# A change to a kernel

A Trainium2 kernel in raw Bass. Each change is traced through the code before it is run; then its result is given, and at the end why.

## The inputs

From the reference program:

~~~python
kernel_name = 'mk_gnn_resnorm_d1_gnn_r8_63f9d4'
_drawn_inputs = setup_inputs
def setup_inputs(seed: int=0):
    np.random.seed(seed)
    _w = jnp.asarray
    def _rec_inputs():
        import jax
        import jax.numpy as jnp
        _gk = jax.random.key(seed)
        x = -0.000202 + 1 * jax.random.normal(jax.random.fold_in(_gk, 1), (6250, 128), jnp.float32)
        src = jax.random.randint(jax.random.fold_in(_gk, 2), (100000,), 0, 6250, jnp.int32)
        dst = jax.random.randint(jax.random.fold_in(_gk, 3), (100000,), 0, 6250, jnp.int32)
        _o = jnp.argsort(dst, stable=True)
        src = src[_o]
        dst = dst[_o]
        edge_attr_128 = -8.16379e-05 + 0.999858 * jax.random.normal(jax.random.fold_in(_gk, 12), (100000, 128), jnp.float32)
        return (x, src, dst, edge_attr_128)
    x, src, dst, edge_attr_128 = _rec_inputs()
    def _L0_gnn_setup():
        import jax, jax.numpy as jnp
        import numpy as np
        N_NODES = 6250
        N_EDGES = 100000
        D_IN = 128
        N_HEADS = 8
        D_OUT = 16
        key = jax.random.key(seed)
        ks = jax.random.split(key, 10)
        HD = N_HEADS * D_OUT
        nfeat = jax.random.normal(ks[0], (N_NODES, D_IN), dtype=jnp.float32)
        efeat = jax.random.normal(ks[1], (N_EDGES, D_IN), dtype=jnp.float32)
        src = jax.random.randint(ks[2], (N_EDGES,), 0, N_NODES, dtype=jnp.int32)
        dst = jax.random.randint(ks[3], (N_EDGES,), 0, N_NODES, dtype=jnp.int32)
        W_fc = jax.random.normal(ks[4], (D_IN, HD), dtype=jnp.float32) * 0.05
        attn_l = jax.random.normal(ks[5], (N_HEADS, D_OUT), dtype=jnp.float32) * 0.05
        attn_r = jax.random.normal(ks[6], (N_HEADS, D_OUT), dtype=jnp.float32) * 0.05
        bias = jnp.zeros((HD,), dtype=jnp.float32)
        W_e = jax.random.normal(ks[7], (D_IN, HD), dtype=jnp.float32) * 0.05
        b_e = jnp.zeros((HD,), dtype=jnp.float32)
        return {'nfeat': nfeat, 'efeat': efeat, 'src': src, 'dst': dst, 'W_fc': W_fc, 'attn_l': attn_l, 'attn_r': attn_r, 'bias': bias, 'W_e': W_e, 'b_e': b_e}
    _L0_gnn_all = _L0_gnn_setup()
    _L0_gnn_in = {k: v for k, v in _L0_gnn_all.items() if k in ('W_fc', 'attn_l', 'attn_r', 'bias', 'W_e', 'b_e')}
    del _L0_gnn_all
    return {'x': x, 'src': src, 'dst': dst, 'edge_attr_128': edge_attr_128, 'L0_gnn_W_fc': _L0_gnn_in['W_fc'], 'L0_gnn_attn_l': _L0_gnn_in['attn_l'], 'L0_gnn_attn_r': _L0_gnn_in['attn_r'], 'L0_gnn_bias': _L0_gnn_in['bias'], 'L0_gnn_W_e': _L0_gnn_in['W_e'], 'L0_gnn_b_e': _L0_gnn_in['b_e']}
def setup_inputs(seed=0):
    import zlib
    import numpy as np
    out = dict(_drawn_inputs(seed))
    spreads = {'L0_gnn_bias': (0.0, 0.1), 'L0_gnn_b_e': (0.0, 0.1)}
    factors = {'L0_gnn_attn_l': 3.013, 'L0_gnn_attn_r': 8.0}
    for name, (base, spread) in spreads.items():
        noise = np.random.default_rng([zlib.crc32(name.encode()), seed]).standard_normal(out[name].shape)
        drawn = base * np.exp(spread * noise) if base else spread * noise
        out[name] = jnp.asarray(drawn.astype(out[name].dtype))
    for name, factor in factors.items():
        out[name] = (out[name] * factor).astype(out[name].dtype)
    return out
~~~

## The kernel

This version passes the check below. Parts that the changes do not touch are left out, as marked.

~~~python
import numpy as np
import concourse.bass as bass
from concourse import mybir
from contextlib import ExitStack
F32 = mybir.dt.float32
I32 = mybir.dt.int32
BF16 = mybir.dt.bfloat16
ENG = mybir.EngineType
ALU = mybir.AluOpType
ACT = mybir.ActivationFunctionType
AX = mybir.AxisListType
P = 128
BIG = float(2.0 ** 100)
# ... lines 14 to 16 left out
SLOPE = 0.2
def top(v):
    return v.bitcast(BF16)[..., 1::2]
class Chain:
    def __init__(self, eng, sem, base):
        self.eng, self.sem, self.base, self.n = eng, sem, base, 0
    def done(self, ins):
        ins.then_inc(self.sem, 1)
        self.n += 1
    def after(self):
        self.eng.wait_ge(self.sem, self.base + self.n)
def gat_layer(nc, x, src, dst, ef, w_fc, attn_l, attn_r, bias, w_e, b_e, out):
    N, D = x.shape
    H, DH = attn_l.shape
    EPAD = src.shape[0]
    ET = EPAD // P
    NT = -(-N // P)
    TAIL = N - (NT - 1) * P
    MC = 16
    COLS = ET + NT + (-(ET + NT)) % MC
    NM = COLS // MC
    NB = -(-COLS // P)
    CP = NB * P
    KD = NT
    RING = 3
    Q = 4
    QC = MC // Q
    ONE, HF, EX, ROW = D, D + 1, 2 * D + 1, 2 * D + 1 + H
    RS = ROW + 1
# ... lines 46 to 54 left out
    with ExitStack() as ctx:
        def sb(name, shape, dt=F32):
            return ctx.enter_context(nc.sbuf_tensor(name, shape, dt))
        def sem(name):
            return ctx.enter_context(nc.semaphore(name))
# ... lines 60 to 62 left out
        acc = sb("acc", [P, (NT + 1) * RS])
        rows = sb("rows", [P, RING, MC, RS])
        S = sb("S", [P, RING, MC, P])
        Sb = sb("Sb", [P, RING, MC, P], BF16)
        ST = sb("ST", [P, MC, P], BF16)
        er_tab = sb("er_tab", [P, (NT + 1) * H])
        er_rest = sb("er_rest", [P, 2, (NT + 1) * H])
        er3 = sb("er3", [P, (NT + 1) * 3 * H], BF16)
        ident_b = sb("ident_b", [P, P], BF16)
        ident = sb("ident", [P, P])
        iota_row = sb("iota_row", [P, P])
        ones_row = sb("ones_row", [1, P])
        dlocT = sb("dlocT", [P, CP])
        lastT = sb("lastT", [P, CP])
        startT = sb("startT", [P, CP])
        srcT = sb("srcT", [P, CP], I32)
# ... lines 79 to 86 stand in the diff
        start_rep = sb("start_rep", [P, MC, H])
        el_now = sb("el_now", [P, MC, H])
        startS = sb("startS", [P, P])
        runmax = sb("runmax", [P, P])
        V = sb("V", [P, MC, 3, H + 1])
        absent = sb("absent", [P, MC])
        muH = sb("muH", [P, H, MC])
        kf_rep = sb("kf_rep", [P, H, MC])
        kb_rep = sb("kb_rep", [P, H, MC])
        upmax = sb("upmax", [P, P])
        MH3 = sb("MH3", [P, 3, H, MC])
        MH = MH3[:, 0, :, :]
        carry = sb("carry", [P, H])
        m_old = sb("m_old", [P, H])
        fz = sb("fz", [P, 2, H])
        fl = sb("fl", [P, 2, H])
        fd = sb("fd", [P, H])
        fac = sb("fac", [P, H])
        erS = sb("erS", [P, P])
        zz = sb("zz", [P, 2, P])
        zl = sb("zl", [P, 2, P])
        zd = sb("zd", [P, P])
# ... lines 109 to 134 left out
        kmrow_b = acc[0:1, 3 * CP:4 * CP]
# ... lines 136 to 141 left out
        t_i = sb("t_i", [P, NB], I32)
        k_i = sb("k_i", [P, NB], I32)
# ... lines 144 to 146 left out
        ps_main = [ps_pair[:, 0:BANK], ps_pair[:, BANK:2 * BANK]]
        ps_st = [bank("ps_st0"), bank("ps_st1")]
        ps_x = bank("ps_x")
        ps_f = bank("ps_f")
        ps_e = bank("ps_e")
# ... lines 152 to 158 stand in the diff
        s_xz = sem("s_xz")
        s_x = [sem("s_x0"), sem("s_x1")]
        s_xt, s_xtc, s_hf, s_hfc = sem("s_xt"), sem("s_xtc"), sem("s_hf"), sem("s_hfc")
        s_er = sem("s_er")
        s_tab = [sem("s_tab0"), sem("s_tab1")]
        s_pre = sem("s_pre")
        s_stb, s_stbc = sem("s_stb"), sem("s_stbc")
        s_ti, s_dg, s_sg, s_tk, s_tkr = sem("s_ti"), sem("s_dg"), sem("s_sg"), sem("s_tk"), sem("s_tkr")
        s_cols = sem("s_cols")
        s_tt, s_ttc = sem("s_tt"), sem("s_ttc")
        s_kmr, s_km, s_kmc = sem("s_kmr"), sem("s_km"), sem("s_kmc")
        s_init = sem("s_init")
# ... lines 171 to 184 stand in the diff
        s_sq, s_var, s_std, s_rt = sem("s_sq"), sem("s_var"), sem("s_std"), sem("s_rt")
        block = ctx.enter_context(nc.Block())
        def fin(n):
            return flat[:, n * EB * D:(n + 1) * EB * D].rearrange("p (k d) -> p k d", d=D)
        x_f, hf_f, es_f, o_f, t_f = fin(0), fin(1), fin(2), fin(3), fin(4)
        esT_f = fin(5)
        sm = flat[:, 6 * EB * D:6 * EB * D + 128]
        def small(n):
# ... lines 193 to 201 stand in the diff
            sp.dma_start(w_sb[:, 0:D], w_fc[:, :]).then_inc(s_w, 16)
            sp.dma_start(attn_b[:, 0, :], attn_l.rearrange("h d -> (h d)").partition_broadcast(P)).then_inc(s_w, 16)
            sp.dma_start(attn_b[:, 1, :], attn_r.rearrange("h d -> (h d)").partition_broadcast(P)).then_inc(s_w, 16)
            sp.dma_start(first_i[:, 0:ET], dst.rearrange("(a t e) -> a t e", a=1, e=P)[:, :, 0]).then_inc(s_first, 16)
            def load_x(c, h):
                sp.dma_start(xin[:, h, :, :],
                             x[bass.ds(c * (XC * P), XC * P), :].rearrange("(k p) d -> p k d", p=P)).then_inc(s_x[h], 16)
            def store_table(c, h):
                sp.wait_ge(s_er, (c + 1) * 2)
                sp.dma_start(node_table[bass.ds(c * (XC * P), XC * P), :].rearrange("(k p) w -> p k w", p=P),
# ... lines 212 to 232 left out
            sp.dma_start(ktab[:, :], tk_dram[1:2, :]).then_inc(s_tkr, 16)
            sp.wait_ge(s_tkr, 32)
            sp.wait_ge(s_init, 1)
            def load_ef(m, r, first):
                ts = columns(ENG.SP, ttab, m, MC, ET - 1)
                for q in range(Q):
                    if not first:
                        sp.wait_ge(s_mm, (m - RING) * MC + (q + 1) * QC)
                    for c in range(q * QC, (q + 1) * QC):
                        sp.dma_start(rows[:, r, c, 0:D], ef[bass.ds(ts[c] * P, P), :]).then_inc(s_ef[r], 16)
# ... lines 243 to 247 left out
            def load_fin(b, whole):
                for buf, table in ((x_f, x), (hf_f, node_table)):
# ... lines 250 to 252 left out
                    else:
                        sp.dma_start(buf[:, 0:EB - 1, :], table[b * EB * P:(NT - 1) * P, 0:D]
                                     .rearrange("(k p) d -> p k d", p=P)).then_inc(s_lx, 16)
                        sp.dma_start(buf[0:TAIL, EB - 1, :], table[(NT - 1) * P:N, 0:D]).then_inc(s_lx, 16)
            sp.wait_ge(s_fl, COLS + 1)
# ... lines 258 to 273 left out
        def _(pool):
            nc.gpsimd.memset(ident[:, :], 0.0).then_inc(s_id0, 1)
# ... lines 276 to 280 left out
            nc.gpsimd.iota(tile_i[:, :], [[1, CP]], base=0, channel_multiplier=0).then_inc(s_iota, 1)
            nc.gpsimd.iota(sid_i[:, :], [[P, NB]], base=0, channel_multiplier=1).then_inc(s_iota, 1)
            pool.wait_ge(s_ti, 1)
            for b in range(NB):
                for table, into, s in ((dst, dcol_i, s_dg), (src, scol_i, s_sg)):
                    nc.gpsimd.indirect_dma_start(
                        out=into[:, b, :], out_offset=None, in_=table.rearrange("(t e) -> t e", e=P),
                        in_offset=bass.IndirectOffsetOnAxis(ap=t_i[:, b:b + 1], axis=0)).then_inc(s, 16)
# ... lines 289 to 292 left out
            def gather(m, r, first):
                for q in range(Q):
                    if not first:
                        pool.wait_ge(s_mm, (m - RING) * MC + (q + 1) * QC)
                        pool.sem_inc(s_tick, 1)
                    if q == 0:
                        nc.gpsimd.tensor_copy(src_now[:, r, :], srcT[:, bass.ds(m * MC, MC)]).then_inc(s_idx, 1)
                        pool.wait_ge(s_idx, m + 1)
                        pool.sem_inc(s_tick, 1)
                    for c in range(q * QC, (q + 1) * QC):
                        nc.gpsimd.indirect_dma_start(
                            out=rows[:, r, c, HF:ROW], out_offset=None, in_=node_table[:, :],
                            in_offset=bass.IndirectOffsetOnAxis(ap=src_now[:, r, c:c + 1], axis=0)).then_inc(s_g[r], 16)
# ... lines 306 to 311 left out
        def _(pe):
# ... lines 313 to 315 left out
            def project(c, h, tiles):
                for a in range(tiles):
                    last = nc.tensor.transpose(ps_st[h][:, a * P:(a + 1) * P], xin[:, h, a, :], ident[:, :])
                    last.then_inc(s_xt, 1)
# ... lines 320 to 337 left out
            for b in range(NB):
                for table in (dloc, lastc, startc, scol):
                    if n >= 1:
                        pe.wait_ge(s_ttc, n)
                    nc.tensor.transpose(ps_t[:, 0:P], table[:, b, :], ident[:, :]).then_inc(s_tt, 1)
# ... lines 343 to 353 left out
            def exact(o, one_hot, parts):
                for s, part in enumerate(parts):
                    last = nc.tensor.matmul(o, one_hot, part, start=s == 0, stop=s == 2)
                return last
            def prepare(m, r):
                pe.wait_ge(s_S, m + 1)
                for h in range(2):
                    pe.wait_ge(s_st, m * 2 + h + 1)
                    for a in range(MC // 2):
                        last = nc.tensor.transpose(ps_st[h][:, :].bitcast(BF16)[:, a * P:(a + 1) * P],
                                                   Sb[:, r, h * (MC // 2) + a, :], ident_b[:, :])
                    last.then_inc(s_stp, 1)
                pe.wait_ge(s_st, m * 2 + 4)
                pe.wait_ge(s_ers, m + 1)
                pe.wait_ge(s_ern, m * MC + MC)
                for c in range(MC):
# ... lines 370 to 417 stand in the diff
                                             skip_group_check=True)
                            o = ps_main[0][:, 0:ROW]
                        else:
                            o = ps_pair[:, bass.ds(banks[c] * BANK, ROW)]
# ... lines 422 to 438 stand in the diff
                for a in range(EB):
                    nc.tensor.transpose(ps_st[a // 4][:, (a % 4) * P:(a % 4 + 1) * P], es_f[:, a, :],
                                        ident[:, :]).then_inc(s_est, 1)
                pe.wait_ge(s_estc, 2 * b + 2)
                for a in range(EB):
                    nc.tensor.matmul(ps_main[a // 4][:, (a % 4) * P:(a % 4 + 1) * P], esT_f[:, a, :], we_sb[:, :],
                                     start=True, stop=True).then_inc(s_he, 1)
            with pe.Fori(0, NEB) as b:
                edge_part(b)
        @block.scalar
        def _(act):
            def table_rows(c, h, tiles):
                act.wait_ge(s_xt, c * XC + tiles)
                nc.scalar.activation(xT[:, h, 0:tiles, :].rearrange("p k d -> p (k d)"),
                                     ps_st[h][:, 0:tiles * P], ACT.Copy).then_inc(s_xtc, 1)
# ... lines 454 to 458 left out
            for b in range(NB):
                for table in (dlocT, lastT, startT, srcT):
                    act.wait_ge(s_tt, n + 1)
                    nc.scalar.activation(table[:, b * P:(b + 1) * P], ps_t[:, 0:P], ACT.Copy).then_inc(s_ttc, 1)
                    n += 1
            half = CP // 2
            for a in range(3):
                for j in range(2):
                    n = a * 2 + j
                    act.wait_ge(s_km, n + 1)
                    nc.scalar.activation(kmask[:, a, j * half:(j + 1) * half], ps_main[n % 2][:, 0:half],
                                         ACT.Copy).then_inc(s_kmc, 1)
# ... lines 471 to 482 stand in the diff
            def stage_er(m):
# ... lines 484 to 516 stand in the diff
                    nc.scalar.activation(esT_f[:, 4 * a:4 * a + tiles, :].rearrange("p k d -> p (k d)"),
                                         ps_st[a][:, 0:tiles * P], ACT.Copy).then_inc(s_estc, 1)
                act.wait_ge(s_sq, b + 1)
                nc.scalar.activation(t_f[:, :, :], o_f[:, :, :], ACT.Square).then_inc(s_var, 1)
                act.wait_ge(s_std, b + 1)
                nc.scalar.activation(small(7), small(6), ACT.Sqrt).then_inc(s_rt, 1)
            with act.Fori(0, NEB) as b:
                last_stage(b)
        @block.vector
        def _(dve):
            pre = Chain(dve, s_pre, 0)
# ... lines 528 to 532 left out
            nc.vector.tensor_reduce(w_sb[:, D:WC].rearrange("p (a h) -> p a h", h=H),
                                    wa[:, :, :].rearrange("p a (h d) -> p a h d", d=DH),
                                    AX.X, ALU.add).then_inc(s_wcat, 1)
# ... lines 536 to 540 left out
            nc.vector.tensor_tensor(first_s[:, 0:ET], first_i[:, 0:ET], tile_i[:, 0:ET], ALU.add).then_inc(s_stb, 1)
# ... lines 542 to 544 left out
            def results(c, h, tiles):
                for g in range(-(-tiles // 2)):
# ... lines 547 to 550 left out
                    nc.vector.tensor_scalar(er_tab[:, bass.ds((c * XC + 2 * g) * H, k * H)]
                                            .rearrange("p (k h) -> p k h", h=H), v[:, :, TW:WC], 1.0, None,
                                            ALU.mult).then_inc(s_hfc, 1)
# ... lines 554 to 613 left out
            pre.done(nc.vector.tensor_scalar(kmrow[:, 2, 0:CP - 1], kmrow[:, 0, 1:CP], -BIG, None, ALU.mult))
# ... lines 615 to 617 left out
            by_macro = kmrow.rearrange("p a (m c) -> p a m c", c=MC)
            pre.done(nc.vector.memset(by_macro[:, 1, :, 0:1], -BIG))
            pre.done(nc.vector.memset(by_macro[:, 2, :, MC - 1:MC], -BIG))
            pre.after()
            dve.sem_inc(s_kmr, 1)
            k_mac = krow.rearrange("p (m c) -> p m c", c=MC)
            b_mac = kmrow_b.rearrange("p (m c) -> p m c", c=MC)
# ... lines 625 to 633 stand in the diff
            dve.wait_ge(s_tab[1], NXC // 2 * 16)
            pre.after()
            pre.done(nc.vector.memset(acc[:, :], 0.0))
            pre.done(nc.vector.memset(rows[:, :, :, ONE:ONE + 1], 1.0))
            pre.done(nc.vector.memset(carry[:, :], -BIG))
            pre.after()
            dve.sem_inc(s_init, 1)
            dve.sem_inc(s_fl, 1)
            dve.sem_inc(s_zd, 1)
            def masks(m):
                cols = bass.ds(m * MC, MC)
# ... lines 645 to 652 stand in the diff
                                        dlocT[:, cols].unsqueeze(2).to_broadcast([P, MC, P]),
                                        ALU.is_equal).then_inc(s_S, 1)
            def add_in(m, ks):
                def add(k, bank_):
                    a = acc[:, bass.ds(k * RS, ROW)]
                    return nc.vector.tensor_tensor(a, a, ps_main[bank_][:, 0:ROW], ALU.add)
                with dve.If(ks[MC - 1] - ks[0] < 2):
                    dve.wait_ge(s_mm, m * MC + MC)
                    add(ks[0], 0).then_inc(s_fl, MC // 2)
                    dve.wait_ge(s_fl, m * MC + (MC // 2 + 1))
                    add(ks[MC - 1], 1).then_inc(s_fl, MC // 2)
                with dve.Else():
                    for c in range(MC):
# ... lines 666 to 766 stand in the diff
                return v.unsqueeze(2).to_broadcast([P, EB, D])
            def batch(b, loaded):
                ep = Chain(dve, s_ep, b * EP)
                A = acc[:, bass.ds(b * (EB * RS), EB * RS)].rearrange("p (k w) -> p k w", w=RS)
                cnt = A[:, :, ONE:ONE + 1].rearrange("p k o -> p (k o)")
                ep.done(nc.vector.tensor_scalar(den_f, A[:, :, EX:ROW], DEN_FLOOR, None, ALU.max))
                ep.done(nc.vector.tensor_scalar(small(0), cnt, 1.0, None, ALU.max))
                ep.done(nc.vector.tensor_scalar(small(1), cnt, 1.0, None, ALU.add))
# ... lines 775 to 780 left out
                nc.vector.tensor_tensor(es_f, A[:, :, 0:D], rows_of(small(3)), ALU.mult).then_inc(s_es, 1)
# ... lines 782 to 803 left out
                nc.vector.tensor_tensor(o_f, o_f, rows_of(small(8)), ALU.add).then_inc(s_sq, 1)
# ... lines 805 to 807 left out
                nc.vector.tensor_scalar(small(6), small(5), 1.0 / D, LN_EPS, ALU.mult, ALU.add).then_inc(s_std, 1)
# ... lines 809 to 812 left out
                nc.vector.tensor_tensor(o_f, o_f, rows_of(small(8)), ALU.mult).then_inc(s_o, 1)
# ... lines 814 to 838 left out
~~~

## The check

Each version is built for the chip and then run in the instruction-level simulator with its race detector on. The run must end, and the outputs must be finite and agree with the reference within bounds. A version can fail by a data race, a semaphore race, a deadlock, NaN or inf, wrong values, a read of memory that it has not written, or a refusal by the build. The simulator fills memory that was never written with NaN and refuses most reads of bytes that still belong to an earlier tile.

## Change 1, to the kernel above

~~~diff
--- before.py
+++ after.py
@@ -79,8 +79,7 @@
         kmask = sb("kmask", [P, 3, CP])
         ktab = sb("ktab", [1, CP], I32)
         ttab = sb("ttab", [1, CP], I32)
-        btab = sb("btab", [1, CP], I32)
-        wtab = sb("wtab", [1, CP], I32)
+        btab = sb("btab", [1, CP // MC * (MC + 1)], I32)
         zeros_b = sb("zeros_b", [P, P], BF16)
         er_now = sb("er_now", [P, MC, 3 * H], BF16)
         src_now = sb("src_now", [P, RING, MC], I32)
@@ -152,7 +151,7 @@
         ps_t = bank("ps_t")
         el_t, start_t = ps_x[:, 0:P], ps_x[:, P:2 * P]
         run_e, mu = ps_f[:, 0:P], ps_f[:, P:P + MC * (H + 1)]
-        er_e, mx_e = ps_e[:, 0:P], ps_e[:, P:2 * P]
+        er_e, mx_e = ps_e[:, 0:P], ps_t[:, 0:P]
         s_id0, s_id, s_iota, s_one = sem("s_id0"), sem("s_id"), sem("s_iota"), sem("s_one")
         s_w, s_bias, s_first = sem("s_w"), sem("s_bias"), sem("s_first")
         s_wcat = sem("s_wcat")
@@ -171,14 +170,14 @@
         s_idx, s_tick = sem("s_idx"), sem("s_tick")
         s_g = [sem(f"s_g{r}") for r in range(RING)]
         s_ef = [sem(f"s_ef{r}") for r in range(RING)]
-        s_prep, s_S, s_Sf = sem("s_prep"), sem("s_S"), sem("s_Sf")
+        s_prep, s_srep, s_S, s_Sf = sem("s_prep"), sem("s_srep"), sem("s_S"), sem("s_Sf")
         s_stp, s_st = sem("s_stp"), sem("s_st")
         s_ere, s_ers = sem("s_ere"), sem("s_ers")
         s_elc, s_ern = sem("s_elc"), sem("s_ern")
         s_elt, s_starts, s_run, s_rune = sem("s_elt"), sem("s_starts"), sem("s_run"), sem("s_rune")
         s_V, s_mu, s_MH, s_mxe = sem("s_V"), sem("s_mu"), sem("s_MH"), sem("s_mxe")
         s_fd, s_fac, s_zd, s_ex, s_prod = sem("s_fd"), sem("s_fac"), sem("s_zd"), sem("s_ex"), sem("s_prod")
-        s_soft = sem("s_soft")
+        s_soft, s_parts = sem("s_soft"), sem("s_parts")
         s_mm, s_fl = sem("s_mm"), sem("s_fl")
         s_lx, s_ep = sem("s_lx"), sem("s_ep")
         s_es, s_est, s_estc, s_he, s_o, s_out = sem("s_es"), sem("s_est"), sem("s_estc"), sem("s_he"), sem("s_o"), sem("s_out")
@@ -193,9 +192,10 @@
             return sm[:, n * EB:(n + 1) * EB]
         den_f = flat[:, 6 * EB * D + 128:6 * EB * D + 128 + EB * H].rearrange("p (k h) -> p k h", h=H)
         rden_f = flat[:, 6 * EB * D + 256:6 * EB * D + 256 + EB * H].rearrange("p (k h) -> p k h", h=H)
-        def columns(engine, table, m, n, most):
-            return nc.values_load_multi_w_load_instructions(table[0:1, bass.ds(m * MC, n)], engines=(engine,),
+        def columns(engine, table, m, n, most, pitch=MC):
+            return nc.values_load_multi_w_load_instructions(table[0:1, bass.ds(m * pitch, n)], engines=(engine,),
                                                             min_val=0, max_val=most)[1]
+        LOOPS = (NM - 2) // RING
         G16 = MC * 16
         @block.sync
         def _(sp):
@@ -370,48 +370,15 @@
                     last = exact(er_e[:, c * H:(c + 1) * H], ST[:, c, :],
                                  [er_now[:, c, s * H:(s + 1) * H] for s in range(3)])
                 last.then_inc(s_ere, 1)
-            def slot(u, r, rm, round_m, chain, main):
-                if main:
-                    banks = columns(ENG.PE, btab, u - 1, MC, 1)
-                    wide = columns(ENG.PE, wtab, u - 1, 1, KD)[0]
-                if main:
-                    main_q(u - 1, rm, round_m, 0, banks, wide)
-                if chain:
-                    pe.wait_ge(s_prep, u * 3 + 3)
-                    nc.tensor.transpose(start_t, start_rep[:, :, :].rearrange("p c h -> p (c h)"), ident[:, :])
-                    pe.wait_ge(s_elc, u + 1)
-                    nc.tensor.transpose(el_t, el_now[:, :, :].rearrange("p c h -> p (c h)"), ident[:, :]).then_inc(s_elt, 1)
-                if main:
-                    main_q(u - 1, rm, round_m, 1, banks, wide)
-                if chain:
-                    pe.wait_ge(s_run, u + 1)
-                    nc.tensor.transpose(run_e, runmax[:, :], ident[:, :]).then_inc(s_rune, 1)
-                if main:
-                    main_q(u - 1, rm, round_m, 2, banks, wide)
-                if chain:
-                    pe.wait_ge(s_V, u + 1)
+            def sums(m, r, round_m):
+                banks = columns(ENG.PE, btab, m, MC + 1, 1, MC + 1)
+                pe.wait_ge(s_ef[r], round_m)
+                pe.wait_ge(s_Sf, m + 1)
+                pe.wait_ge(s_fl, m * MC + 1)
+                with pe.If(banks[MC] < 1):
                     for c in range(MC):
-                        last = exact(mu[:, c * (H + 1):(c + 1) * (H + 1)], Sb[:, r, c, :],
-                                     [top(V[:, c, s, :]) for s in range(3)])
-                    last.then_inc(s_mu, 1)
-                if main:
-                    main_q(u - 1, rm, round_m, 3, banks, wide)
-                if chain:
-                    pe.wait_ge(s_MH, u + 1)
-                    for c in range(MC):
-                        last = exact(mx_e[:, c * H:(c + 1) * H], ST[:, c, :],
-                                     [top(MH3[:, s, :, :])[:, :, c] for s in range(3)])
-                    last.then_inc(s_mxe, 1)
-                    prepare(u + 1, (r + 1) % RING)
-            def main_q(m, r, round_m, q, banks, wide):
-                if q == 0:
-                    pe.wait_ge(s_ef[r], round_m)
-                    pe.wait_ge(s_Sf, m + 1)
-                    pe.wait_ge(s_fl, m * MC + 1)
-                pe.wait_ge(s_prod, m * Q + q + 1)
-                cs = range(q * QC, (q + 1) * QC)
-                with pe.If(wide < 2):
-                    for c in cs:
+                        if c % QC == 0:
+                            pe.wait_ge(s_prod, m * Q + c // QC + 1)
                         if c == 0:
                             nc.tensor.matmul(ps_main[1][:, 0:ROW], zeros_b[:, :], Sb[:, r, 0:3, :]
                                              .rearrange("p c n -> p (c n)")[:, 0:ROW], start=True, stop=False,
@@ -422,17 +389,72 @@
                         nc.tensor.matmul(o, S[:, r, c, :], rows[:, r, c, 0:ROW], start=c == 0, stop=True,
                                          skip_group_check=True).then_inc(s_mm, 1)
                 with pe.Else():
-                    for c in cs:
+                    for c in range(MC):
+                        if c % QC == 0:
+                            pe.wait_ge(s_prod, m * Q + c // QC + 1)
                         if c > 0:
                             pe.wait_ge(s_fl, m * MC + (c + 1))
                         nc.tensor.matmul(ps_main[0][:, 0:ROW], S[:, r, c, :], rows[:, r, c, 0:ROW],
                                          start=True, stop=True, skip_group_check=True).then_inc(s_mm, 1)
-            prepare(0, 0)
-            slot(0, 0, None, None, True, False)
-            with pe.Fori(0, (NM - 1) // RING) as i:
+            def turn_el(m):
+                pe.wait_ge(s_srep, m + 1)
+                nc.tensor.transpose(start_t, start_rep[:, :, :].rearrange("p c h -> p (c h)"), ident[:, :])
+                pe.wait_ge(s_elc, m + 1)
+                nc.tensor.transpose(el_t, el_now[:, :, :].rearrange("p c h -> p (c h)"), ident[:, :]).then_inc(s_elt, 1)
+            def turn_runs(m):
+                pe.wait_ge(s_run, m + 1)
+                nc.tensor.transpose(run_e, runmax[:, :], ident[:, :]).then_inc(s_rune, 1)
+            def turn_S(m, r):
+                pe.wait_ge(s_S, m + 1)
+                for h in range(2):
+                    pe.wait_ge(s_st, m * 2 + h + 1)
+                    for a in range(MC // 2):
+                        last = nc.tensor.transpose(ps_st[h][:, :].bitcast(BF16)[:, a * P:(a + 1) * P],
+                                                   Sb[:, r, h * (MC // 2) + a, :], ident_b[:, :])
+                    last.then_inc(s_stp, 1)
+            def maxima_to_nodes(m, r):
+                pe.wait_ge(s_V, m + 1)
+                for c in range(MC):
+                    last = exact(mu[:, c * (H + 1):(c + 1) * (H + 1)], Sb[:, r, c, :],
+                                 [top(V[:, c, s, :]) for s in range(3)])
+                last.then_inc(s_mu, 1)
+            def er_to_edges(m):
+                pe.wait_ge(s_st, m * 2 + 4)
+                pe.wait_ge(s_ers, m + 1)
+                pe.wait_ge(s_ern, m * MC + MC)
+                for c in range(MC):
+                    last = exact(er_e[:, c * H:(c + 1) * H], ST[:, c, :],
+                                 [er_now[:, c, s * H:(s + 1) * H] for s in range(3)])
+                last.then_inc(s_ere, 1)
+            def maxima_to_edges(m):
+                pe.wait_ge(s_MH, m + 1)
+                for c in range(MC):
+                    last = exact(mx_e[:, c * H:(c + 1) * H], ST[:, c, :],
+                                 [top(MH3[:, s, :, :])[:, :, c] for s in range(3)])
+                last.then_inc(s_mxe, 1)
+            def slot(u, rn, rm, round_m, begin):
+                if rm is not None:
+                    sums(u - 1, rm, round_m)
+                if begin:
+                    turn_el(u + 1)
+                maxima_to_edges(u)
+                if begin:
+                    turn_runs(u + 1)
+                    turn_S(u + 1, rn)
+                    maxima_to_nodes(u + 1, rn)
+                    er_to_edges(u + 1)
+            turn_el(0)
+            turn_S(0, 0)
+            turn_runs(0)
+            maxima_to_nodes(0, 0)
+            er_to_edges(0)
+            slot(0, 1, None, None, True)
+            with pe.Fori(0, LOOPS) as i:
                 for j in range(RING):
-                    slot(i * RING + (1 + j), (1 + j) % RING, j, i * G16 + G16, True, True)
-            slot(NM, None, (NM - 1) % RING, ((NM - 1) // RING + 1) * G16, False, True)
+                    slot(i * RING + (1 + j), (2 + j) % RING, j, i * G16 + G16, True)
+            for u in range(LOOPS * RING + 1, NM):
+                slot(u, (u + 1) % RING, (u - 1) % RING, ((u - 1) // RING + 1) * G16, u + 1 < NM)
+            sums(NM - 1, (NM - 1) % RING, ((NM - 1) // RING + 1) * G16)
             pe.wait_ge(s_bias, 48)
             def edge_part(b):
                 pe.wait_ge(s_es, b + 1)
@@ -471,12 +493,13 @@
             act.wait_ge(s_init, 1)
             act.sem_inc(s_st, 2)
             act.sem_inc(s_ers, 1)
-            def prepare(m):
-                act.wait_ge(s_mxe, m + 1)
-                for h in range(2):
-                    act.wait_ge(s_stp, m * 2 + h + 1)
-                    nc.scalar.activation(ST[:, h * (MC // 2):(h + 1) * (MC // 2), :].rearrange("p c n -> p (c n)"),
-                                         ps_st[h][:, :].bitcast(BF16), ACT.Copy).then_inc(s_st, 1)
+            def place_ST(m, h):
+                if h == 0:
+                    act.wait_ge(s_mxe, m + 1)
+                act.wait_ge(s_stp, m * 2 + h + 1)
+                nc.scalar.activation(ST[:, h * (MC // 2):(h + 1) * (MC // 2), :].rearrange("p c n -> p (c n)"),
+                                     ps_st[h][:, :].bitcast(BF16), ACT.Copy).then_inc(s_st, 1)
+            def place_er(m):
                 act.wait_ge(s_ere, m + 1)
                 act.wait_ge(s_zd, m + 1)
                 nc.scalar.activation(erS[:, :], er_e, ACT.Copy).then_inc(s_ers, 1)
@@ -484,33 +507,45 @@
                 ks = columns(ENG.Activation, ktab, m, MC, KD)
                 for c in range(MC):
                     nc.scalar.activation(er_now[:, c, :], er3[:, bass.ds(ks[c] * (3 * H), 3 * H)], ACT.Copy).then_inc(s_ern, 1)
-            def softmax(m, r, round_g):
+            def take_el(m, r, round_g):
                 act.wait_ge(s_g[r], round_g)
                 nc.scalar.activation(el_now[:, :, :], rows[:, r, :, EX:ROW], ACT.Copy).then_inc(s_elc, 1)
                 act.wait_ge(s_elt, m + 1)
                 nc.scalar.activation(startS[:, :], start_t, ACT.Copy).then_inc(s_starts, 1)
-                act.wait_ge(s_fd, m + 1)
-                nc.scalar.activation(fac[:, :], fd[:, :], ACT.Exp).then_inc(s_fac, 1)
+            def weights(m, r):
                 act.wait_ge(s_zd, m + 2)
                 nc.scalar.activation(rows[:, r, :, EX:ROW], zd[:, :].rearrange("p (c h) -> p c h", h=H),
                                      ACT.Exp).then_inc(s_ex, 1)
             def widen(m, r):
                 act.wait_ge(s_S, m + 1)
                 nc.scalar.activation(S[:, r, :, :], Sb[:, r, :, :], ACT.Copy).then_inc(s_Sf, 1)
+            def slot(u, r, rn, round_n, begin):
+                if begin:
+                    stage_er(u + 1)
+                act.wait_ge(s_fd, u + 1)
+                nc.scalar.activation(fac[:, :], fd[:, :], ACT.Exp).then_inc(s_fac, 1)
+                if begin:
+                    take_el(u + 1, rn, round_n)
+                    place_ST(u + 1, 0)
+                weights(u, r)
+                if begin:
+                    place_ST(u + 1, 1)
+                    place_er(u + 1)
+                    widen(u + 1, rn)
             act.sem_inc(s_mxe, 1)
+            stage_er(0)
+            take_el(0, 0, G16)
+            place_ST(0, 0)
+            place_ST(0, 1)
+            place_er(0)
             widen(0, 0)
-            stage_er(0)
-            prepare(0)
-            softmax(0, 0, G16)
-            widen(1, 1)
-            stage_er(1)
-            prepare(1)
-            with act.Fori(0, (NM - 1) // RING) as i:
+            slot(0, 0, 1, G16, True)
+            with act.Fori(0, LOOPS) as i:
                 for j in range(RING):
-                    softmax(i * RING + (1 + j), (1 + j) % RING, i * G16 + (1 + (1 + j) // RING) * G16)
-                    widen(i * RING + (2 + j), (2 + j) % RING)
-                    stage_er(i * RING + (2 + j))
-                    prepare(i * RING + (2 + j))
+                    slot(i * RING + (1 + j), (1 + j) % RING, (2 + j) % RING,
+                         i * G16 + (1 + (2 + j) // RING) * G16, True)
+            for u in range(LOOPS * RING + 1, NM):
+                slot(u, u % RING, (u + 1) % RING, ((u + 1) // RING + 1) * G16, u + 1 < NM)
             def last_stage(b):
                 for a, tiles in ((0, 4), (1, EB - 4)):
                     act.wait_ge(s_est, b * EB + (4 if a == 0 else EB))
@@ -625,9 +660,12 @@
             k_first = k_mac[:, :, 0:1].to_broadcast([1, CP // MC, MC])
             pre.done(nc.vector.tensor_tensor(b_mac, k_mac, k_first, ALU.subtract))
             pre.after()
-            pre.done(nc.vector.tensor_copy(wtab[:, :].rearrange("p (m c) -> p m c", c=MC),
-                                           b_mac[:, :, MC - 1:MC].to_broadcast([1, CP // MC, MC])))
-            pre.done(nc.vector.tensor_scalar(btab[:, :], kmrow_b, 1.0, None, ALU.min))
+            by_macro = btab[:, :].rearrange("p (m c) -> p m c", c=MC + 1)
+            pre.done(nc.vector.tensor_scalar(by_macro[:, :, 0:MC], b_mac, 1.0, None, ALU.min))
+            pre.after()
+            pre.done(nc.vector.tensor_scalar(b_mac[:, :, MC - 1:MC], b_mac[:, :, MC - 1:MC], -1.0, 0.0, ALU.add, ALU.max))
+            pre.after()
+            pre.done(nc.vector.tensor_scalar(by_macro[:, :, MC:MC + 1], b_mac[:, :, MC - 1:MC], 1.0, None, ALU.min))
             dve.wait_ge(s_ttc, 4 * NB)
             dve.wait_ge(s_kmc, 6)
             dve.wait_ge(s_tab[0], (NXC // 2 + 1) * 16)
@@ -645,8 +683,9 @@
                 for rep_, table in ((kf_rep, kmask[:, 1, cols]), (kb_rep, kmask[:, 2, cols])):
                     nc.vector.tensor_scalar(rep_[:, :, :], table.unsqueeze(1).to_broadcast([P, H, MC]), 1.0, None,
                                             ALU.mult).then_inc(s_prep, 1)
-                nc.vector.tensor_scalar(start_rep[:, :, :], startT[:, cols].unsqueeze(2).to_broadcast([P, MC, H]), 1.0,
-                                        None, ALU.mult).then_inc(s_prep, 1)
+            def starts(m):
+                nc.vector.tensor_scalar(start_rep[:, :, :], startT[:, bass.ds(m * MC, MC)].unsqueeze(2)
+                                        .to_broadcast([P, MC, H]), 1.0, None, ALU.mult).then_inc(s_srep, 1)
             def build(m, r):
                 cols = bass.ds(m * MC, MC)
                 nc.vector.tensor_tensor(Sb[:, r, :, :], iota_row[:, :].unsqueeze(1).to_broadcast([P, MC, P]),
@@ -666,101 +705,116 @@
                         dve.wait_ge(s_mm, m * MC + (c + 1))
                         dve.wait_ge(s_fl, m * MC + (c + 1))
                         add(ks[c], 0).then_inc(s_fl, 1)
-            SOFT = 20
-            def slot(u, r, chain, main):
-                ks = columns(ENG.DVE, ktab, u - 1, MC + 1, KD) if main and chain else \
-                    columns(ENG.DVE, ktab, u - (1 if main else 0), MC, KD)
-                k0 = ks[-1] if main else ks[0]
-                if chain:
-                    cols = bass.ds(u * MC, MC)
-                    soft = Chain(dve, s_soft, u * SOFT)
-                    dve.wait_ge(s_starts, u + 1)
-                    nc.vector.tensor_tensor_scan(runmax[:, :], startS[:, :], el_t, -BIG, ALU.add, ALU.max).then_inc(s_run, 1)
-                if chain:
-                    last = lastT[:, cols].unsqueeze(2)
-                    dve.wait_ge(s_rune, u + 1)
-                    soft.done(nc.vector.tensor_tensor(V[:, :, 0, 0:H], run_e.rearrange("p (c h) -> p c h", h=H),
-                                                      last.to_broadcast([P, MC, H]), ALU.mult))
-                    soft.done(nc.vector.tensor_scalar(V[:, :, 0, H:H + 1], last, 1.0, None, ALU.mult))
-                    soft.after()
-                    soft.done(nc.vector.tensor_tensor(V[:, :, 1, :], V[:, :, 0, :], top(V[:, :, 0, :]), ALU.subtract))
-                    soft.after()
-                    nc.vector.tensor_tensor(V[:, :, 2, :], V[:, :, 1, :], top(V[:, :, 1, :]), ALU.subtract).then_inc(s_V, 1)
-                    build(u + 1, (r + 1) % RING)
-                if chain:
-                    er_k0 = er_tab[:, bass.ds(k0 * H, H)]
-                    mu_v = mu.rearrange("p (c w) -> p c w", w=H + 1)
-                    dve.wait_ge(s_mu, u + 1)
-                    soft.done(nc.vector.tensor_scalar(absent[:, :], mu_v[:, :, H:H + 1].rearrange("p c o -> p (c o)"),
-                                                      BIG, -BIG, ALU.mult, ALU.add))
-                    soft.done(nc.vector.tensor_tensor(m_old[:, :], carry[:, :],
-                                                      kmask[:, 0, bass.ds(u * MC, 1)].to_broadcast([P, H]), ALU.add))
-                    soft.after()
-                    soft.done(nc.vector.tensor_tensor(muH[:, :, :].rearrange("p h c -> p c h"), mu_v[:, :, 0:H],
-                                                      absent[:, :].unsqueeze(2).to_broadcast([P, MC, H]), ALU.add))
-                    soft.after()
-                    soft.done(nc.vector.tensor_tensor(muH[:, :, 0], muH[:, :, 0], m_old[:, :], ALU.max))
-                    dve.wait_ge(s_prep, u * 3 + 3)
-                    soft.after()
-                    soft.done(nc.vector.tensor_tensor_scan(upmax[:, :], kf_rep[:, :, :].rearrange("p h c -> p (h c)"),
-                                                           muH[:, :, :].rearrange("p h c -> p (h c)"), -BIG,
-                                                           ALU.add, ALU.max))
-                    soft.after()
-                    soft.done(nc.vector.tensor_tensor_scan(MH.rearrange("p h c -> p (h c)")[:, ::-1],
-                                                           kb_rep[:, :, :].rearrange("p h c -> p (h c)")[:, ::-1],
-                                                           upmax[:, ::-1], -BIG, ALU.add, ALU.max))
-                    soft.after()
-                    soft.done(nc.vector.tensor_tensor(MH3[:, 1, :, :], MH, top(MH), ALU.subtract))
-                    soft.after()
-                    nc.vector.tensor_tensor(MH3[:, 2, :, :], MH3[:, 1, :, :], top(MH3[:, 1, :, :]),
-                                            ALU.subtract).then_inc(s_MH, 1)
-                    soft.done(nc.vector.tensor_copy(carry[:, :], MH[:, :, MC - 1]))
-                    soft.done(nc.vector.tensor_tensor(fz[:, 0, :], m_old[:, :], er_k0, ALU.add))
-                    soft.done(nc.vector.tensor_tensor(fz[:, 1, :], MH[:, :, 0], er_k0, ALU.add))
-                    soft.after()
-                    soft.done(nc.vector.scalar_tensor_tensor(out=fl[:, :, :], in0=fz[:, :, :], scalar=SLOPE, in1=fz[:, :, :],
-                                                             op0=ALU.mult, op1=ALU.max))
-                    soft.after()
-                    nc.vector.tensor_tensor(fd[:, :], fl[:, 0, :], fl[:, 1, :], ALU.subtract).then_inc(s_fd, 1)
+            def run_maxima(m):
+                dve.wait_ge(s_starts, m + 1)
+                nc.vector.tensor_tensor_scan(runmax[:, :], startS[:, :], el_t, -BIG, ALU.add, ALU.max).then_inc(s_run, 1)
+            PARTS = 3
+            SOFT = 17
+            def parts_of_maxima(m):
+                parts = Chain(dve, s_parts, m * PARTS)
+                last = lastT[:, bass.ds(m * MC, MC)].unsqueeze(2)
+                dve.wait_ge(s_rune, m + 1)
+                parts.done(nc.vector.tensor_tensor(V[:, :, 0, 0:H], run_e.rearrange("p (c h) -> p c h", h=H),
+                                                  last.to_broadcast([P, MC, H]), ALU.mult))
+                parts.done(nc.vector.tensor_scalar(V[:, :, 0, H:H + 1], last, 1.0, None, ALU.mult))
+                parts.after()
+                parts.done(nc.vector.tensor_tensor(V[:, :, 1, :], V[:, :, 0, :], top(V[:, :, 0, :]), ALU.subtract))
+                parts.after()
+                nc.vector.tensor_tensor(V[:, :, 2, :], V[:, :, 1, :], top(V[:, :, 1, :]), ALU.subtract).then_inc(s_V, 1)
+                assert parts.n == PARTS, parts.n
+            def slot(u, r, rnn, main, begin, ahead):
+                if main:
+                    ks = columns(ENG.DVE, ktab, u - 1, MC + 1, KD)
+                else:
+                    ks = columns(ENG.DVE, ktab, u, 1, KD)
+                k0 = ks[-1]
+                soft = Chain(dve, s_soft, u * SOFT)
+                er_k0 = er_tab[:, bass.ds(k0 * H, H)]
+                mu_v = mu.rearrange("p (c w) -> p c w", w=H + 1)
+                dve.wait_ge(s_mu, u + 1)
+                soft.done(nc.vector.tensor_scalar(absent[:, :], mu_v[:, :, H:H + 1].rearrange("p c o -> p (c o)"),
+                                                  BIG, -BIG, ALU.mult, ALU.add))
+                soft.done(nc.vector.tensor_tensor(m_old[:, :], carry[:, :],
+                                                  kmask[:, 0, bass.ds(u * MC, 1)].to_broadcast([P, H]), ALU.add))
+                soft.after()
+                soft.done(nc.vector.tensor_tensor(muH[:, :, :].rearrange("p h c -> p c h"), mu_v[:, :, 0:H],
+                                                  absent[:, :].unsqueeze(2).to_broadcast([P, MC, H]), ALU.add))
+                soft.after()
+                soft.done(nc.vector.tensor_tensor(muH[:, :, 0], muH[:, :, 0], m_old[:, :], ALU.max))
+                dve.wait_ge(s_prep, u * 2 + 2)
+                soft.after()
+                soft.done(nc.vector.tensor_tensor_scan(upmax[:, :], kf_rep[:, :, :].rearrange("p h c -> p (h c)"),
+                                                       muH[:, :, :].rearrange("p h c -> p (h c)"), -BIG,
+                                                       ALU.add, ALU.max))
+                soft.after()
+                soft.done(nc.vector.tensor_tensor_scan(MH.rearrange("p h c -> p (h c)")[:, ::-1],
+                                                       kb_rep[:, :, :].rearrange("p h c -> p (h c)")[:, ::-1],
+                                                       upmax[:, ::-1], -BIG, ALU.add, ALU.max))
+                soft.after()
+                soft.done(nc.vector.tensor_tensor(MH3[:, 1, :, :], MH, top(MH), ALU.subtract))
+                soft.after()
+                nc.vector.tensor_tensor(MH3[:, 2, :, :], MH3[:, 1, :, :], top(MH3[:, 1, :, :]),
+                                        ALU.subtract).then_inc(s_MH, 1)
+                soft.done(nc.vector.tensor_copy(carry[:, :], MH[:, :, MC - 1]))
+                soft.done(nc.vector.tensor_tensor(fz[:, 0, :], m_old[:, :], er_k0, ALU.add))
+                soft.done(nc.vector.tensor_tensor(fz[:, 1, :], MH[:, :, 0], er_k0, ALU.add))
+                soft.after()
+                soft.done(nc.vector.scalar_tensor_tensor(out=fl[:, :, :], in0=fz[:, :, :], scalar=SLOPE, in1=fz[:, :, :],
+                                                         op0=ALU.mult, op1=ALU.max))
+                soft.after()
+                nc.vector.tensor_tensor(fd[:, :], fl[:, 0, :], fl[:, 1, :], ALU.subtract).then_inc(s_fd, 1)
                 if main:
                     add_in(u - 1, ks)
-                if chain:
-                    dve.wait_ge(s_mxe, u + 2)
-                    dve.wait_ge(s_ers, u + 2)
-                    soft.done(nc.vector.tensor_tensor(zz[:, 0, :].rearrange("p (c h) -> p c h", h=H), rows[:, r, :, EX:ROW],
-                                                      erS[:, :].rearrange("p (c h) -> p c h", h=H), ALU.add))
-                    soft.done(nc.vector.tensor_tensor(zz[:, 1, :], mx_e, erS[:, :], ALU.add))
-                    soft.after()
-                    soft.done(nc.vector.scalar_tensor_tensor(out=zl[:, :, :], in0=zz[:, :, :], scalar=SLOPE, in1=zz[:, :, :],
-                                                             op0=ALU.mult, op1=ALU.max))
-                    soft.after()
-                    soft.done(nc.vector.tensor_tensor(zl[:, 0, :], zl[:, 0, :], zl[:, 1, :], ALU.subtract))
-                    soft.after()
-                    nc.vector.tensor_scalar(zd[:, :], zl[:, 0, :], 0.0, None, ALU.min).then_inc(s_zd, 1)
-                if chain:
+                if begin:
+                    run_maxima(u + 1)
+                dve.wait_ge(s_mxe, u + 2)
+                dve.wait_ge(s_ers, u + 2)
+                soft.done(nc.vector.tensor_tensor(zz[:, 0, :].rearrange("p (c h) -> p c h", h=H), rows[:, r, :, EX:ROW],
+                                                  erS[:, :].rearrange("p (c h) -> p c h", h=H), ALU.add))
+                soft.done(nc.vector.tensor_tensor(zz[:, 1, :], mx_e, erS[:, :], ALU.add))
+                soft.after()
+                soft.done(nc.vector.scalar_tensor_tensor(out=zl[:, :, :], in0=zz[:, :, :], scalar=SLOPE, in1=zz[:, :, :],
+                                                         op0=ALU.mult, op1=ALU.max))
+                soft.after()
+                soft.done(nc.vector.tensor_tensor(zl[:, 0, :], zl[:, 0, :], zl[:, 1, :], ALU.subtract))
+                soft.after()
+                nc.vector.tensor_scalar(zd[:, :], zl[:, 0, :], 0.0, None, ALU.min).then_inc(s_zd, 1)
+                if begin:
+                    parts_of_maxima(u + 1)
+                dve.wait_ge(s_fac, u + 1)
+                if main:
+                    dve.wait_ge(s_fl, u * MC + 1)
+                a = acc[:, bass.ds(k0 * RS + HF, D)].rearrange("p (h d) -> p h d", d=DH)
+                soft.done(nc.vector.tensor_tensor(a, a, fac[:, :].unsqueeze(2).to_broadcast([P, H, DH]), ALU.mult))
+                a = acc[:, bass.ds(k0 * RS + EX, H)]
+                soft.done(nc.vector.tensor_tensor(a, a, fac[:, :], ALU.mult))
+                dve.wait_ge(s_ex, u + 1)
+                soft.after()
+                for q in range(Q):
+                    cs = slice(q * QC, (q + 1) * QC)
+                    a = rows[:, r, cs, HF:EX].rearrange("p c (h d) -> p c h d", d=DH)
+                    nc.vector.tensor_tensor(a, a, rows[:, r, cs, EX:ROW].unsqueeze(3).to_broadcast([P, QC, H, DH]),
+                                            ALU.mult).then_inc(s_prod, 1)
+                assert soft.n == SOFT, soft.n
+                if begin:
                     masks(u + 1)
-                    dve.wait_ge(s_fac, u + 1)
-                    if main:
-                        dve.wait_ge(s_fl, u * MC + 1)
-                    a = acc[:, bass.ds(k0 * RS + HF, D)].rearrange("p (h d) -> p h d", d=DH)
-                    soft.done(nc.vector.tensor_tensor(a, a, fac[:, :].unsqueeze(2).to_broadcast([P, H, DH]), ALU.mult))
-                    a = acc[:, bass.ds(k0 * RS + EX, H)]
-                    soft.done(nc.vector.tensor_tensor(a, a, fac[:, :], ALU.mult))
-                    soft.after()
-                    dve.wait_ge(s_ex, u + 1)
-                    for q in range(Q):
-                        cs = slice(q * QC, (q + 1) * QC)
-                        a = rows[:, r, cs, HF:EX].rearrange("p c (h d) -> p c h d", d=DH)
-                        nc.vector.tensor_tensor(a, a, rows[:, r, cs, EX:ROW].unsqueeze(3).to_broadcast([P, QC, H, DH]),
-                                                ALU.mult).then_inc(s_prod, 1)
-                    assert soft.n == SOFT, soft.n
+                if ahead:
+                    build(u + 2, rnn)
+                    starts(u + 2)
             masks(0)
+            starts(0)
             build(0, 0)
-            slot(0, 0, True, False)
-            with dve.Fori(0, (NM - 1) // RING) as i:
+            run_maxima(0)
+            parts_of_maxima(0)
+            build(1, 1)
+            starts(1)
+            slot(0, 0, 2, False, True, True)
+            with dve.Fori(0, LOOPS) as i:
                 for j in range(RING):
-                    slot(i * RING + (1 + j), (1 + j) % RING, True, True)
-            slot(NM, None, False, True)
+                    slot(i * RING + (1 + j), (1 + j) % RING, j % RING, True, True, True)
+            for u in range(LOOPS * RING + 1, NM):
+                slot(u, u % RING, (u + 2) % RING, True, u + 1 < NM, u + 2 < NM)
+            add_in(NM - 1, columns(ENG.DVE, ktab, NM - 1, MC, KD))
             dve.wait_ge(s_fl, COLS + 1)
             EP = 20
             def rows_of(v):
~~~

### Trace

1. Hunks in order.
 - Tables: `wtab` goes, `btab` becomes 56 groups of 17 int32.
 - PSUM: `mx_e` moves from bank `ps_e` to `ps_t[:, 0:P]`.
 - Semaphores: `s_srep` and `s_parts` are added.
 - `columns` gains `pitch`; `LOOPS` is new.
 - PE: `slot`/`main_q` become `sums`, `turn_el`, `turn_runs`, `turn_S`, `maxima_to_nodes`, `er_to_edges`, `maxima_to_edges`, with work for u+1 begun in slot u.
 - ACT: `prepare`/`softmax` are split and interleaved.
 - DVE setup: `btab` gets a flag column.
 - DVE: `starts` leaves `masks`; `run_maxima` and `parts_of_maxima` run one macro ahead, `build` two ahead; `SOFT` is 17 and `PARTS` 3.

2. Sizes. N=6250 gives NT=49. If the 100000 edges are padded to 782 tiles, 831 columns round up to COLS=832, NM=52, CP=896, LOOPS=50//3=16. `Fori` covers u=1..48 and the unrolled tail u=49..51, then `sums(51)` and `add_in(51)`. `btab` takes 56*17*4=3808 B in place of two tables of 3584 B, so space shrinks.

3. Ring indices. PE at u=3i+1+j sums m=3i+j in ring j with round i+1; at u=49 it is ring 0, round 17. ACT at u takes u+1=3i+2+j, ring (2+j)%3, round i+1+(2+j)//3. DVE builds u+2=3i+3+j in ring j. The tail formulas agree. All match.

4. Flag column. b_mac's last entry w is the spread. It becomes max(w-1,0), then min 1: w=0,1 give 0 and w=2 gives 1. `banks[MC] < 1` is therefore w<2, the same test as DVE's `ks[MC - 1] - ks[0] < 2`. Each in-place step has `pre.after()` ahead of it, and the last is covered by the `pre.after()` before `memset(acc...)`, which overwrites `kmrow_b`. PE first loads `btab` in `sums(0)`, after `s_srep` from DVE, which follows that wait. Ordered.

5. Chain counts. Soft: absent, m_old, muH, muH0, upmax, MH, MH3[1], carry, fz, fz, fl, zz, zz, zl, zl, acc, acc = 17. Parts: 3. `s_prep` is now 2 per macro, and the wait is `u * 2 + 2`. The asserts hold.

6. Does the prologue run? PE `turn_el(0)` needs `s_srep` 1 (DVE `starts(0)`) and `s_elc` 1 (ACT `take_el(0)`, after `stage_er(0)`). `turn_S(0,0)` needs `s_S` 1 and `s_st` 2 from the initial increments. `turn_runs(0)` needs the scan, which needs `s_starts` 1. `er_to_edges(0)` needs `s_st` 4 from both `place_ST(0,.)` and `s_ern` 16. ACT `place_er(0)` finds `s_zd` 1 from the initial increment. No cycle.

7. `stage_er(0)` formerly stood after `widen(0, 0)` and its `s_S` wait. Does it now read `ktab` or `er3` early? It still follows `act.wait_ge(s_init, 1)`. The lines that fill `krow` and `er3` are left out; the printed code between `s_init` and `build(0, 0)` holds only increments and mask work, so the removed `s_S` wait brought no table ordering that `s_init` lacks in the printed lines.

8. Middle trip, deadlock at u=10. PE `sums(9)` needs `s_prod` up to 40 (DVE slot 9), `s_Sf` 10 (ACT slot 8) and `s_fl` 145 (`add_in(8)`, DVE slot 9). In the wide branch it alternates with `add_in(9)`, which DVE reaches after `mu(10)`, issued in PE slot 9. `turn_el(11)` needs `starts(11)` (DVE slot 9) and `take_el(11)`, which ACT reaches after `s_fd` 11, sent before `add_in(9)`. The gather for 11 needs `sums(8)`. `turn_runs(11)` needs `run_maxima(11)`, after `add_in(9)` and `s_starts` 12. `turn_S(11)` needs `build(11)` from slot 9. ACT `weights(10)` needs zd(10), which needs `s_mxe` 12 (`maxima_to_edges(10)`) and `s_ers` 12 (`place_er(10)`, slot 9). `er_to_edges(11)` needs `place_ST(11,1)` after `weights(10)`. All flow forward.

9. PSUM `ps_x`. `turn_el(u+1)` overwrites start_t and el_t; PE passed `s_run` u+1 in `turn_runs(u)`, and that scan followed `s_starts` u+1. Both readers are finished.

10. PSUM `ps_f`. `turn_runs(u+1)` waits for the scan of u+1, issued after mu(u) was read and chained. `maxima_to_nodes(u+1)` waits `s_V`, whose instruction follows `parts.after()` over the read of run_e. Neither DVE read overlaps a PE write in that bank.

11. PSUM `ps_e` and `ps_t`. `er_to_edges(u+1)` can run while DVE reads `mx_e` of u. Is that a conflict? `er_e` is in `ps_e` and `mx_e` now in `ps_t`: different banks. `er_e` reuse waits `s_ers` u+2, ACT's copy of u. `mx_e` reuse waits `s_MH` u+1, sent after the chained zz(u-1). Setup reads of `ps_t` precede `dve.wait_ge(s_ttc, 4 * NB)`. The two `ps_st` banks are guarded by `s_st` and `s_stp` as separate halves.

12. Sb. `build(u+2)` overwrites the slot of u-1. Its last readers are `widen(u-1)` and the zero matmul on `Sb[:, r, 0:3, :]`. `sums(u-1)` waits `s_Sf`, and DVE waits for its `s_mm` in `add_in(u-1)` before the build; the zero matmul has no increment, but by the Trainium skill's TensorE page matmuls start and complete in program order. `build(1,1)` and `build(2,2)` land on fresh slots.

13. S. `widen(u+1)` overwrites ring u-2. ACT has passed `s_elt` u+2, incremented after PE issued all of `sums(u-1)`, hence after `sums(u-2)` completed. Closed by `act.wait_ge(s_elt, m + 1)`.

14. One-copy SBUF tiles, next writer against last reader.
 - `start_rep`: `starts(u+2)` follows `s_starts` u+2, behind the transposes.
 - `el_now`: `take_el(u)` waited `s_elt` u+1.
 - `startS`: rewritten after `s_elt` u+2, itself after `s_run` u+1.
 - `runmax`: `s_rune` waited in parts(u).
 - `V`: `s_mu` u+1.
 - `er_now`: `s_ere` u+1 in `place_er(u)`.
 - `ST`: `s_mxe` u+2.
 - `MH3`: `s_mxe` u+2 on DVE.
 - `erS`: `s_zd` u+2.
 - `zd`: `s_ex`.
 - `fd`: `s_fac`.
 - `fac`: `soft.after()` before prod, then `s_fd`.
 - `kf_rep`, `kb_rep`: masks(u+1) follows the chained scans.

15. Same-engine reads after writes on DVE. The acc scaling of u follows `s_fl` u*16+1. `add_in(u)` in the next slot follows the `soft.after()` that now stands after `s_ex`. zz reads gathered rows ordered by ACT's `s_g` wait, then `place_er(u)` and `s_ers`.

16. Semaphore meeting points. `s_mxe` gets one ACT increment and then PE's; the first PE one needs `place_ST(0,.)`, past ACT's wait for 1. For `s_g[r]`, the next round starts only after the first `QC` matmuls of `sums` of that macro, behind the ACT wait. No ambiguous wait appears.

17. End. DVE slot 50 begins 51 with no build; slot 51 adds 50, then `add_in(51)` brings `s_fl` to 833 = COLS+1. DVE loads 17 entries of `ktab` from 50*16, ending at 817 < 896. `btab` ends at 52*17=884 < 952.

18. Build. New operands are ordinary DVE forms, and `columns(..., 1, KD)` returns a list, as the old `[0]` shows. The unrolled tail loads more register values per engine, while 17 live at once matches before; how registers are reused is not printed.

19. Weighing. No fault follows from the printed lines. The riskiest new access is `build(u+2)` over Sb of u-1, closed by the `s_mm` waits in `add_in(u-1)`; next is the early `er_to_edges(u+1)`, closed by the bank split. What remains is register pressure and left-out lines. The forecast is a pass.

Verdict before the run: it passes the check (chance of passing: 84 in 100).

### Result

The version passed the check.

## Why change 1 passed

A near version failed with a data race:

~~~text
PsumBankConflict: PSUM bank conflict (core 0): PE WRITE(ps_e) and the earlier Activation READ(ps_e) both use PSUM bank 6, partitions 0-31, and nothing orders them: the earlier instruction is Activation instruction #1292 and engine PE is only synchronized with Activation instructions through #1291.
Prior Instruction I-8411 : ACT Activation wait:S[s_zd]>=52 out=[dt.float32@erS_set:[[128, 128], [1, 128]]] in=[dt.float32@ps_e_set:[[512, 128], [1, 128]], 0, 1, 0] func=ActivationFunctionType.Copy  update:S[s_ers]++1
[cut]
~~~

From that version to this one:

~~~diff
--- before.py
+++ after.py
@@ -152,5 +152,5 @@
         el_t, start_t = ps_x[:, 0:P], ps_x[:, P:2 * P]
         run_e, mu = ps_f[:, 0:P], ps_f[:, P:P + MC * (H + 1)]
-        er_e, mx_e = ps_e[:, 0:P], ps_e[:, P:2 * P]
+        er_e, mx_e = ps_e[:, 0:P], ps_t[:, 0:P]
         s_id0, s_id, s_iota, s_one = sem("s_id0"), sem("s_id"), sem("s_iota"), sem("s_one")
         s_w, s_bias, s_first = sem("s_w"), sem("s_bias"), sem("s_first")
~~~

The tightest place is the last macro. `place_er(51)` copies `er_e` out of `ps_e`. This is the printed ACT read, since `act.wait_ge(s_zd, m + 1)` gives its `S[s_zd]>=52`.

PE then issues `maxima_to_edges(51)`, likely the unnamed write. Its `pe.wait_ge(s_MH, m + 1)` needs `s_MH` 52, and DVE sends that before its own `s_ers` 53 wait. Nothing on that path covers the copy.

For u up to 50, `turn_el(u + 1)` comes first. Its `s_elc` wait is met by an ACT instruction issued after `place_er(u)`. At u=51 `begin` is false, so that cover is gone. The kernel before had `pe.wait_ge(s_elc, u + 1)` ahead of `mx_e` in every chain slot.

In this version `er_e, mx_e = ps_e[:, 0:P], ps_t[:, 0:P]` puts the two in different banks. The near version differs only there, and its run reports bank 6. The rule is in the message and the Trainium skill's PSUM page: two engines on one bank and quadrant must be ordered, even at disjoint columns. Reuse of `ps_t` is ordered by `s_MH`, which follows DVE's chained `mx_e` read of the macro before.

On a chip. No chip run of this version is shown, and a pass in the simulator leaves that open.

The trace in hindsight. The forecast was right, but step 11 credited the bank split with the wrong pair. It says "`er_to_edges(u+1)` can run while DVE reads `mx_e` of u". That is false: `maxima_to_nodes(u+1)` first waits `s_V` u+2, sent by `parts_of_maxima(u+1)` after the chained zz reads of u. Step 19's "the early `er_to_edges(u+1)`, closed by the bank split" is false likewise: the split closes ACT's copy in `place_er(51)` against `maxima_to_edges(51)`, a pair never examined. The recounts hold: 17 and 3 chained, 833, 817, 884, 3808 B. Step 7 rested on left-out lines, and step 18 on unprinted register reuse. The pass settles both for the check only.

To carry over. When a software pipeline is shifted so that work for u+1 orders accesses of u, recheck the last trip, where that work is absent, for every two regions that share a PSUM bank, disjoint columns included.
